# A change to a kernel

A Trainium2 kernel in raw Bass. Each change is traced through the code before it is run; then its result is given, and at the end why.

## The inputs

From the reference program:

~~~python
kernel_name = 'mk_flamingo_gated_d2_seqx_r8_b286d2'
~~~

The reference program's inputs, by name, type and shape:

~~~text
x: float32 [4, 256, 128]
ctx_512: float32 [4, 512, 64]
g_xattn: float32 [2]
g_ffn: float32 [2]
L0_xattn_Wk: float32 [128, 128]
L0_xattn_bk: float32 [128]
L0_xattn_Wq: float32 [128, 128]
L0_xattn_bq: float32 [128]
L0_xattn_Wv: float32 [128, 128]
L0_xattn_bv: float32 [128]
L0_xattn_Wck: float32 [64, 128]
L0_xattn_bck: float32 [128]
L0_xattn_Wcq: float32 [128, 128]
L0_xattn_bcq: float32 [128]
L0_xattn_Wcv: float32 [64, 128]
L0_xattn_bcv: float32 [128]
L0_xattn_Wp: float32 [128, 128]
L0_xattn_bp: float32 [128]
L0_ffn_gate_w: float32 [8, 128]
L0_ffn_wi_gate: float32 [8, 512, 128]
L0_ffn_wi_up: float32 [8, 512, 128]
L0_ffn_wo: float32 [8, 128, 512]
L1_xattn_Wq: float32 [128, 128]
L1_xattn_bq: float32 [128]
L1_xattn_Wk: float32 [64, 128]
L1_xattn_bk: float32 [128]
L1_xattn_Wv: float32 [64, 128]
L1_xattn_bv: float32 [128]
L1_ffn_Wg: float32 [8, 128]
L1_ffn_bg: float32 [8]
L1_ffn_w1: float32 [8, 256, 128]
L1_ffn_w2: float32 [8, 128, 128]
~~~

## The kernel

This version passes the check below. Parts that the changes do not touch are left out, as marked.

~~~python
import math
from contextlib import ExitStack
import concourse.bass as bass
from concourse import mybir
F32 = mybir.dt.float32
BF16 = mybir.dt.bfloat16
U32 = mybir.dt.uint32
ALU = mybir.AluOpType
ACT = mybir.ActivationFunctionType
AX = mybir.AxisListType
P = 128
BANK = 512
# ... lines 13 to 18 left out
def flamingo_gated_kernel(nc, a, out):
    B, S, D = a["x"].shape
    SC, DC = a["ctx_512"].shape[1:]
# ... lines 22 to 24 left out
    NT = B * S // P
# ... lines 26 to 29 left out
    E = a["L0_ffn_gate_w"].shape[0]
# ... lines 31 to 39 left out
    KW = S + SC
# ... lines 41 to 48 left out
    with ctx:
        def sb(name, shape, dt=F32):
            return ctx.enter_context(nc.sbuf_tensor(name, shape, dt))
        def sem(name):
            return ctx.enter_context(nc.semaphore(name))
        x_sb = sb("x_sb", [P, NT, D])
# ... lines 55 to 75 left out
        tanh_g = sb("tanh_g", [P, 4])
        gw_rows = sb("gw_rows", [E, 2, D])
        gw_t = sb("gw_t", [P, 2, E])
        ident = sb("ident", [P, P])
# ... lines 80 to 83 left out
        ones_b = sb("ones_b", [P, KW], BF16)
# ... lines 85 to 103 left out
        N_P_PARTS = P_BATCHES * 3 * XW // (2 * BANK)
        N_P_MORE = NPT - 2 * (2 * XW // BANK) - N_P_PARTS
        p_more = sb("p_more", [P, N_P_MORE * BANK])
        p_slots = [x.rearrange("p (s n) -> p s n", n=BANK)[:, i, :]
                   for x, m in ((qk[:, :, :].rearrange("p s n -> p (s n)"), 2 * XW // BANK),
                                (qk_r[:, :, :].rearrange("p s n -> p (s n)"), 2 * XW // BANK),
                                (p_more[:, :], N_P_MORE),
                                (parts[:, 0:P_BATCHES].rearrange("p b c n -> p (b c n)")[:, 0:N_P_PARTS * 2 * BANK]
                                 .bitcast(F32), N_P_PARTS)) for i in range(m)]
        ot_sb = sb("ot_sb", [P, BANK])
# ... lines 114 to 121 left out
        x1_sb = sb("x1_sb", [P, NT, D])
        c_sb = x1_sb[:, :, :].rearrange("p t (u d) -> p (t u) d", d=DC)
# ... lines 124 to 129 left out
        w_top = sb("w_top", [P, 2, NT])
# ... lines 131 to 169 left out
        hh1 = q_place(0, 2 * BANK).rearrange("p (s k) -> p s k", s=2)
# ... lines 171 to 173 left out
        got = sb("got", [P, 2, NT, D])
        bv_wide = got[:, 0, 0, :]
        k1_t = q_place(AFTER_HH + 6 * D, NC * P)
        sg = qk_r[:, :, SC:SC + BANK]
        acc = k_place(3, 0, NT * D).rearrange("p (t d) -> p t d", t=NT)
        v1 = q_place(AFTER_HH + 6 * D + NC * P, NC * D).rearrange("p (t d) -> p t d", t=NC)
        q1_t = qk[:, :, SC:SC + BANK]
        def q1_of(first, end):
            return q1_t[:, first // (BANK // P), first % (BANK // P) * P:first % (BANK // P) * P + (end - first) * P]
        raw1 = raw1_f.rearrange("p (e m d) -> p e m d", e=E, m=3)
        w1_t = k_place(0, 0, E * 3 * P).rearrange("p (e m f) -> p e m f", e=E, m=3)
        p1 = qk[:, :, 0:SC]
        p1_t = qk_r[:, :, 0:SC]
# ... lines 187 to 192 stand in the diff
        in_x = [sem(f"in_x{i}") for i in range(2)]
        in_ctx = [sem(f"in_ctx{i}") for i in range(2)]
        in_wck = sem("in_wck")
        in_wq = sem("in_wq")
        in_w = sem("in_w")
        wide_in = sem("wide_in")
        in_late = sem("in_late")
# ... lines 200 to 204 left out
        stats_in = [sem(f"stats_in{i}") for i in range(4)]
        rstd_in = [sem(f"rstd_in{i}") for i in range(4)]
        h_in = [sem(f"h_in{i}") for i in range(4)]
# ... lines 208 to 235 left out
        x1_in = sem("x1_in")
# ... lines 237 to 252 left out
        got_in = [[sem(f"got_in{s}{k}") for k in range(2)] for s in range(3)]
# ... lines 254 to 257 left out
        wt_in = [sem(f"wt_in{i}") for i in range(2)]
# ... lines 259 to 262 left out
        dn_taken = [sem(f"dn_taken{i}") for i in range(2)]
        kv1_full = sem("kv1_full")
        kv1_act = sem("kv1_act")
        q1_full = sem("q1_full")
        q1_act = sem("q1_act")
        sc1_full = sem("sc1_full")
        nm1_in = sem("nm1_in")
        p1_in = sem("p1_in")
        p1t_full = sem("p1t_full")
# ... lines 272 to 277 stand in the diff
        def linker(eng, s):
            count = [0]
            def link(ins):
                count[0] += 1
                ins.then_inc(s, 1)
                eng.wait_ge(s, count[0])
            return link
# ... lines 285 to 319 left out
        turn_at = {u[1]: i for i, u in enumerate(pass1) if u[0] == "turn"}
        turn_at[NPART - 1] = len(pass1)
        split_after = {b: max(i for i, u in enumerate(pass1) if u[0] != "turn" and u[1] == b)
# ... lines 323 to 331 left out
        NHT = TOK // BANK
        TPH = BANK // P
        EARLY = 3 * QT
        EARLY_AT = dict(rows=81, project=83, turn=89, router=91, count=94)
        BACK = ((0, 2), (2, 4), (4, 8))
        ROWS_AT, QUERIES_AT = 1, 2
        def groups_of(i):
            return {0: ((0, 2), (2, 4), (4, 8)), 1: ((0, EARLY), (EARLY, 8)), 2: BACK}.get(i, ((0, 4), (4, 8)))
        def expert_weights(e):
# ... lines 341 to 346 stand in the diff
        N_ZERO = 2
        FAR = 1.0e6
        N_CONSTS = 14
        DOWN_AFTER = 1
        KV1_BANK = [2, 3, 4, 5] * 2
        N_IN_LATE = 10
        N_IN_WCK, N_IN_WQ, N_IN_W = 2, 6, 7
        UNITS1 = [(s, e) for s in range(NHT) for e in range(E)]
        CHOOSE_AFTER, WEIGH_AFTER = 2, 3
        HALF_AFTER, ROUTER_AFTER = 1, 2
        DN_BANK = [6, 7, 1, 0]
        W_BANK = [2, 4, 5, 6]
# ... lines 359 to 365 stand in the diff
        def gate_up_bank(i, m):
            return bank(GU_BANK[i % 3] + m)[:, 0:SLOTS]
        def down_bank(e, t):
            return bank(LAST_DOWN[t] if e == E - 1 else 6)
        WEIGH_AT = 16
        def taken_after(i):
            return 0 if i < WEIGH_AFTER else min(i, 2 * (i - WEIGH_AFTER) + 1)
# ... lines 373 to 375 left out
        PIECE, TPP = BANK // LAST_PIECES, TPH // LAST_PIECES
# ... lines 377 to 416 left out
        def _(sp):
            x_in, c_in = a["x"].rearrange("b (t p) d -> p (b t) d", p=P), a["ctx_512"].rearrange("b (t p) d -> p (b t) d", p=P)
            sp.dma_start(x_sb[:, 0:QT, :], x_in[:, 0:QT, :]).then_inc(in_x[0], 16)
# ... lines 420 to 422 left out
            sp.dma_start(x_sb[:, QT:NT, :], x_in[:, QT:NT, :]).then_inc(in_x[1], 16)
            sp.dma_start(c_sb[:, CT:NC, :], c_in[:, CT:NC, :]).then_inc(in_ctx[1], 16)
            def pad(b):
                for r in (M_ROW, M_ROW + 1):
                    sp.dma_start(every(kcat, b, r), ones_b[:, :]).then_inc(pad_in[b], 16)
# ... lines 428 to 448 left out
            def load_late():
# ... lines 450 to 454 left out
                load(b1_row[:, :], a["L1_xattn_bq"].unsqueeze(0))
                for w, n in ((w1_k, "k"), (w1_v, "v")):
                    load(w[0:DC, :], a["L1_xattn_W" + n])
                    load(w[DC:DC + 1, :], a["L1_xattn_b" + n].unsqueeze(0))
                assert count[0] == N_IN_LATE, count[0]
            def load_experts(b):
                if b < 3:
                    sp.wait_ge(s2_full, 3 * H * (b + 1))
                for e in (2 * b, 2 * b + 1):
                    for m, w in enumerate(expert_weights(e)):
# ... lines 465 to 469 left out
            for n in range(NPART):
# ... lines 471 to 486 left out
                if n in (3, 4):
                    for rows, w in zero_rows[n - 3:n - 2]:
                        n_each = rows.shape[0] * rows.shape[1] // P // w
                        sp.dma_start(rows.rearrange("r d -> (r d)").rearrange("(p m w) -> p m w", p=P, w=w),
                                     zeros[:, 0:w].unsqueeze(1).to_broadcast([P, n_each, w])).then_inc(zeroed, 16)
# ... lines 492 to 510 left out
            for s, (first, end) in enumerate(BACK):
                for k in range(2):
                    sp.dma_start(got[:, k, first:end, :], back[k, :, first:end, :]).then_inc(got_in[s][k], 16)
            out_v = out.rearrange("b (t p) d -> p (b t) d", p=P)
            done_tiles = [(0, TPH)] + [(TPH + c * TPP, TPH + (c + 1) * TPP) for c in range(LAST_PIECES)]
            for n, (first, end) in enumerate(done_tiles):
                sp.wait_ge(dn_taken[1], E if n == 0 else LAST_UNIT + n)
                sp.dma_start(out_v[:, first:end, :], x_sb[:, first:end, :]).then_inc(stored, 16)
            sp.wait_ge(stored, 16 * len(done_tiles))
        @block.gpsimd
        def _(pool):
# ... lines 522 to 529 left out
            link(pool.memset(ident[:, :], 0.0))
            const(pool.affine_select(out=ident[:, :], in_=ident[:, :], pattern=[[-1, P]], compare_op=ALU.not_equal,
# ... lines 532 to 534 left out
            pool.memset(ones_b[:, :], 1.0).then_inc(zero_in, 1)
            def rstd_group(i, first, end):
                tiles = slice(first, end)
                pool.wait_ge(stats_in[i], end)
# ... lines 539 to 549 left out
            const(pool.tensor_copy(ident_b[:, :], ident[:, :]))
# ... lines 551 to 554 left out
            const(pool.affine_select(out=upto_b[:, :], in_=ones_b[:, 0:P], pattern=[[1, P]], compare_op=ALU.is_ge,
# ... lines 556 to 564 left out
            link(pool.tensor_scalar(rank_off[:, :], rank_off[:, :], CAPACITY - 0.5, float(TOK), ALU.is_ge, ALU.mult))
            const(pool.tensor_scalar(rank_off[:, :], rank_off[:, :], -1.0, None, ALU.add))
# ... lines 567 to 579 left out
            def normalise(n):
                pool.wait_ge(rec_in, n + 1)
                link(pool.tensor_tensor(o_n[:, n % 2].rearrange("p k h d -> p (k h) d"),
                                        o_sb[:, n % 2].rearrange("p k h d -> p (k h) d")[:, :, 0:HD],
                                        o_rec[:, n % 2].rearrange("p k h -> p (k h)").unsqueeze(2)
                                        .to_broadcast([P, 2 * QT * QUAD, HD]), ALU.mult))
                b, at = n // (H // QUAD), n % (H // QUAD) * QUAD * HD
                pool.tensor_tensor(y_sb[:, QT * b:QT * (b + 1), at:at + QUAD * HD],
                                   o_n[:, n % 2, 0:QT].rearrange("p t h d -> p t (h d)"),
                                   o_n[:, n % 2, QT:2 * QT].rearrange("p t h d -> p t (h d)"),
                                   ALU.add).then_inc(y_in, 1)
            def add_bias():
                pool.wait_ge(in_late, 16 * N_IN_LATE)
                pool.wait_ge(tanh_in, 1)
                link(pool.tensor_tensor(b_p[:, :], b_p[:, :], bp_v[:, :], ALU.add))
                link(pool.tensor_scalar(bp_g[:, :], b_p[:, :], tanh_g[:, 0:1], None, ALU.mult))
                pool.tensor_tensor(x1_sb[:, :, :], x_sb[:, :, :], bp_g[:, :].unsqueeze(1).to_broadcast([P, NT, D]),
                                   ALU.add).then_inc(xb_in, 1)
# ... lines 598 to 606 left out
            for n in range(SPLIT_POOL, NPART - 1):
                head = next(x for x in range(0, NHEAD, 2) if pass1_before(3 * x // 2) > split_after[n])
                split_before.setdefault(head, []).append(n)
            for head in range(NHEAD):
# ... lines 611 to 618 left out
                if head % QUAD == 1 and 3 * QUAD <= head < (TAIL + 3) * QUAD:
                    normalise(head // QUAD - 3)
# ... lines 621 to 627 left out
            pool.wait_ge(zeroed, 16 * N_ZERO)
            pool.wait_ge(put_in, 1)
            for i in range(2 * EARLY):
                if i == RSTD_PUT:
                    rstd_group(1, *groups_of(1)[1])
                put(i // 2, i % 2)
            pool.wait_ge(put_in, 2)
# ... lines 635 to 640 stand in the diff
                for t in range(NST):
                    if e == E - 1 and t > 0:
                        pool.wait_ge(dn_taken[0], E + t)
                    m = ST_ROWS[t]
                    pool.indirect_dma_start(out=rows_back[:, :],
                                            out_offset=bass.IndirectOffsetOnAxis(ap=back_at[0:m, e, t:t + 1], axis=0),
                                            in_=eo[0:m, e % 2, t, :], in_offset=None, bounds_check=last_back,
# ... lines 648 to 653 left out
        def _(act):
# ... lines 655 to 660 left out
            act.dma_start(w_ck[DC:DC + 1, :], a["L0_xattn_bck"].unsqueeze(0)).then_inc(in_wck, 16)
            for c, name in ((B_Q, "bq"), (B_CQ, "bcq"), (B_K, "bk")):
                act.dma_start(b_rows[c:c + 1, :], a["L0_xattn_" + name].unsqueeze(0)).then_inc(in_wq, 16)
            act.wait_ge(consts, 2)
            act.activation(table[:, :], half_neg[:, 0:1], ACT.Exp)
            def split_middle(b):
                act.wait_ge(rest_in, b + 1)
                act.activation(parts[:, b, 1, :], qk_r[:, b % 2, :], ACT.Copy).then_inc(mid_in, 1)
            for j, (kind, i) in enumerate(jobs):
                if j == job_at("k", 0) + 1:
                    load(w_v[:, :], a["L0_xattn_Wv"])
                    load(bv_col[:, :], a["L0_xattn_bv"].unsqueeze(1))
                    load(w_cv[0:DC, :], a["L0_xattn_Wcv"])
                    load(w_cv[DC:DC + 1, :], a["L0_xattn_bcv"].unsqueeze(0))
# ... lines 675 to 690 left out
                if kind == "ct":
                    act.activation(c_t[0:DC, i * BANK:(i + 1) * BANK], src[0:DC, :], ACT.Copy).then_inc(job_act, 1)
                elif kind == "xt":
                    act.activation(h_t[:, i * S:(i + 1) * S], src[:, 0:S], ACT.Copy).then_inc(job_act, 1)
                elif kind == "bias":
                    act.activation(b_col[:, :], src[:, 0:3], ACT.Copy).then_inc(job_act, 1)
# ... lines 697 to 704 left out
                elif kind == "bv":
                    act.activation(bp_v[:, :], src[:, 0:D], ACT.Copy).then_inc(job_act, 1)
                elif kind == "v":
                    act.activation(v_aug[:, QT * i:QT * (i + 1), :, 0:HD],
                                   src[:, 0:QT * D].rearrange("p (t h d) -> p t h d", t=QT, h=H),
                                   ACT.Copy).then_inc(job_act, 1)
                elif kind == "cv":
                    act.activation(v_aug[:, NT + CT * i:NT + CT * (i + 1), :, 0:HD],
                                   src.rearrange("p (t h d) -> p t h d", t=CT, h=H), ACT.Copy).then_inc(job_act, 1)
                else:
                    act.activation(dst[:, QW + S:XW], src[:, :], ACT.Copy).then_inc(job_act, 1)
                    if i >= SPLIT_DVE:
                        act.wait_ge(job_act, taken_count(j))
                        act.activation(parts[:, i, 0, :], dst, ACT.Copy).then_inc(high_act, 1)
            act.wait_ge(in_w, 16 * N_IN_W)
            act.activation(tanh_g[:, :], gates[:, :], ACT.Tanh).then_inc(tanh_in, 1)
            def take_values(n):
# ... lines 722 to 724 left out
                act.activation(ot_sb[:, :], bank(O_BANK), ACT.Copy).then_inc(ot_in, 1)
            act.wait_ge(parts_in, B)
            parts_under = {}
            for i in range(N_P_PARTS):
                for n in range(i * 2 * BANK // (3 * XW), ((i + 1) * 2 * BANK - 1) // (3 * XW) + 1):
                    if n not in parts_under.values():
                        parts_under[NPT - N_P_PARTS + i] = n
            def take_sums(n):
# ... lines 733 to 735 left out
                act.activation(o_sb[:, n % 2], s2_bank(ot_place[n]).rearrange("p (k h c) -> p k h c", k=2 * QT, h=QUAD)
                               [:, :, :, 0:HA], ACT.Copy).then_inc(p_in, 1)
            for u in range(3 * NHEAD):
                head, w = 2 * (u // 6) + u % 2, (S + P if u % 6 < 2 else BANK)
# ... lines 740 to 751 left out
            def take_ht(i):
                act.wait_ge(ht_full[i], 1)
                act.activation(h_t[:, 0:BANK], bank(0), ACT.Copy).then_inc(ht_act[i], 1)
# ... lines 755 to 757 left out
            def take_weights(e, j):
# ... lines 759 to 762 left out
                act.activation(w_t[e][:, j, :], bank(W_BANK[k % N_W]), ACT.Copy).then_inc(wt_in[0], 1)
            def routed_experts():
                def take_down(e):
# ... lines 766 to 768 left out
                    act.activation(eo[:, e % 2, 0:2], bank(6)[:, 0:2 * D].rearrange("p (t d) -> p t d", t=2), ACT.Copy)
                    for side in range(2):
                        ins = act.activation(eo[0:HALF, e % 2, 2, side * HALF:(side + 1) * HALF],
                                             bank(6)[side * HALF:(side + 1) * HALF, 2 * D:2 * D + HALF], ACT.Copy)
                    ins.then_inc(dn_taken[0], 1)
# ... lines 774 to 778 left out
                def take_last_down(t):
# ... lines 780 to 782 left out
                    if t < NST - 1:
                        ins = act.activation(eo[:, (E - 1) % 2, t], down_bank(E - 1, t)[:, t * D:(t + 1) * D], ACT.Copy)
                    else:
                        for side in range(2):
                            ins = act.activation(eo[0:HALF, (E - 1) % 2, 2, side * HALF:(side + 1) * HALF],
                                                 down_bank(E - 1, 2)[side * HALF:(side + 1) * HALF, 2 * D:2 * D + HALF],
                                                 ACT.Copy)
                    ins.then_inc(dn_taken[0], 1)
# ... lines 791 to 822 left out
            for j in range(2 * B):
                act.wait_ge(kv1_full, j + 1)
                src = bank(KV1_BANK[j])
                if j < B:
                    act.activation(k1_t[:, j * BANK:(j + 1) * BANK], src, ACT.Copy).then_inc(kv1_act, 1)
                else:
                    dst = v1[:, CT * (j - B):CT * (j - B + 1), :]
                    act.activation(dst, src.rearrange("p (t d) -> p t d", t=CT), ACT.Copy).then_inc(kv1_act, 1)
            routed_experts()
            act.activation(table[:, :], half_neg[:, 0:1], ACT.Exp)
            def take_weights1(e):
                act.wait_ge(tr_full[1], e + 1)
                act.activation(w1_t[:, e], bank(W1_BANK[e])[:, 0:3 * P].rearrange("p (m f) -> p m f", m=3),
                               ACT.Copy).then_inc(wt_in[1], 1)
            def take_rows(s):
                first, end = BACK[s]
                act.wait_ge(ht_full[2], s + 1)
                act.activation(h_t[:, first * P:end * P], bank(HT_BANK)[:, 0:(end - first) * P],
                               ACT.Copy).then_inc(ht_act[2], 1)
            def take_queries(s):
                first, end = BACK[s]
                act.wait_ge(q1_full, s + 1)
                act.activation(q1_of(first, end), bank(Q1_BANK)[:, 0:(end - first) * P], ACT.Identity,
                               bias=b1_col[:, :]).then_inc(q1_act, 1)
            def exp1(t):
                act.wait_ge(nm1_in, t + 1)
                if t >= 2:
                    act.wait_ge(p1t_full, t - 1)
                act.activation(p1[:, t % 2, :], bank(t % 2), ACT.Exp, bias=s1_nmax[:, t:t + 1],
                               accum_out=s1_sum[:, t:t + 1]).then_inc(p1_in, 1)
            def take_turned1(t):
                act.wait_ge(p1t_full, t + 1)
# ... lines 855 to 860 stand in the diff
            take_queries(0)
# ... lines 862 to 873 stand in the diff
        @block.vector
        def _(dve):
            link = linker(dve, dve_step)
            def permute(dst, src):
                dve.tensor_copy(dst.rearrange("k (par d pair) -> k par d pair", pair=PAIR, par=PAR),
                                src[:, :].rearrange("k (pair par d) -> k par d pair", pair=PAIR, par=PAR))\
                   .then_inc(perm_in, 1)
            def halves(s):
                return range(s * TPH, (s + 1) * TPH)
            def padded_variance(i, first, end):
                dve.tensor_scalar(ln_rstd[:, first:end], ln_mv[:, first:end, 1], EPS, None,
                                  ALU.add).then_inc(stats_in[i], end - first)
            def statistics(i, s, x):
                tiles = range(*groups_of(i)[s])
                for t in tiles:
                    ins = dve.bn_stats(ln_stats[:, t, :], x[:, t, :])
                link(ins)
                for t in tiles:
                    ins = dve.bn_aggr(ln_mv[:, t, :], ln_stats[:, t, :])
                link(ins)
                padded_variance(i, *groups_of(i)[s])
            def normalise(i, s, x):
                dve.wait_ge(rstd_in[i], s + 1)
                for t in range(*groups_of(i)[s]):
                    dve.tensor_scalar(h_sb[:, t, :], x[:, t, :], ln_mv[:, t, 0:1], ln_rstd[:, t:t + 1],
                                      ALU.subtract, ALU.mult).then_inc(h_in[i], 1)
            dve.memset(zeros[:, :], 0.0).then_inc(zero_in, 1)
            dve.wait_ge(in_x[0], 16)
            statistics(0, 0, x_sb)
            dve.wait_ge(in_wck, 16 * N_IN_WCK)
            permute(w_perm[0:DC + 1, 3, :], w_ck)
            normalise(0, 0, x_sb)
# ... lines 906 to 909 left out
            statistics(0, 1, x_sb)
# ... lines 911 to 924 left out
            statistics(0, 2, x_sb)
            normalise(0, 1, x_sb)
            dve.wait_ge(job_act, taken_count(job_at("q", 0)))
            split(0, 0, QW, False)
            normalise(0, 2, x_sb)
# ... lines 930 to 957 left out
            for i, u in enumerate(pass1):
# ... lines 959 to 984 left out
            def divide_last(n):
# ... lines 986 to 989 left out
                link(dve.tensor_tensor(o_n[:, n % 2], turned[:, :, :, 0:HD],
                                       o_rec[:, n % 2].unsqueeze(3).to_broadcast([P, 2 * QT, QUAD, HD]), ALU.mult))
                b, at = n // (H // QUAD), n % (H // QUAD) * QUAD * HD
                dve.tensor_tensor(y_sb[:, QT * b:QT * (b + 1), at:at + QUAD * HD],
                                  o_n[:, n % 2, 0:QT].rearrange("p t h d -> p t (h d)"),
                                  o_n[:, n % 2, QT:2 * QT].rearrange("p t h d -> p t (h d)"),
                                  ALU.add).then_inc(y_tail, 1)
# ... lines 997 to 1000 left out
            def add_projected(number, place, at, first, end):
                rows = x1_sb[:, first:end, :].rearrange("p t d -> p (t d)")
                dve.wait_ge(proj_full, number)
                dve.scalar_tensor_tensor(out=rows, in0=bank(place)[:, at:at + (end - first) * P], scalar=tanh_g[:, 0:1], in1=rows,
                                         op0=ALU.mult, op1=ALU.add).then_inc(x1_in, 1)
            def take_ht(i):
                dve.wait_ge(ht_full[i], 2)
                dve.tensor_copy(h_t[:, BANK:TOK], bank(1)).then_inc(ht_dve[i], 1)
            def choose(layer, group=0, first=0, end=NT):
# ... lines 1010 to 1014 left out
                else:
                    link(dve.tensor_tensor(lg[:, tiles, :], src, b_g[:, :].unsqueeze(1).to_broadcast([P, n, E]), ALU.add))
# ... lines 1017 to 1024 left out
                link(dve.tensor_tensor(pick[:, :, tiles, :],
                                       iota_e[:, :].unsqueeze(1).unsqueeze(1).to_broadcast([P, 2, n, E]),
                                       top_f[:, :, tiles].unsqueeze(3).to_broadcast([P, 2, n, E]), ALU.is_equal))
                if layer == 0:
                    dve.tensor_copy(pick_b[:, :, tiles, :], pick[:, :, tiles, :]).then_inc(pick_in, 1)
            def weigh(layer):
                dve.wait_ge(e_gap_in[layer], 1)
                link(dve.tensor_scalar(w_top[:, 1, :], e_gap[:, :], 1.0, None, ALU.add))
                link(dve.reciprocal(w_top[:, 0, :], w_top[:, 1, :]))
                link(dve.tensor_tensor(w_top[:, 1, :], w_top[:, 0, :], e_gap[:, :], ALU.mult))
            def combine():
                link(dve.scalar_tensor_tensor(out=pick[:, :, :, :].rearrange("p k t e -> p (k t) e"),
                                              in0=pick[:, :, :, :].rearrange("p k t e -> p (k t) e"),
                                              scalar=tanh_g[:, 3:4],
                                              in1=w_top[:, :, :].rearrange("p k t -> p (k t)").unsqueeze(2)
                                              .to_broadcast([P, 2 * NT, E]), op0=ALU.mult, op1=ALU.mult))
                link(dve.tensor_tensor(comb[:, :, :], pick[:, 0, :, :], pick[:, 1, :, :], ALU.add))
            def flat(x):
                return x[:, :, :].rearrange("p k t -> p (k t)")
            def route(group, first, end):
# ... lines 1045 to 1047 left out
                link(dve.scalar_tensor_tensor(out=of(slot_base), in0=of(top_f), scalar=float(SLOTS),
                                              in1=of(slot_base), op0=ALU.mult, op1=ALU.add))
                dve.wait_ge(count_full, group + 1)
                link(dve.tensor_tensor(chosen[:, :, first:end, :],
                                       bank(COUNT_BANK[group])[:, 0:2 * n * E].rearrange("p (k t e) -> p k t e", k=2, t=n),
                                       pick[:, :, first:end, :], ALU.mult))
                link(dve.tensor_reduce(of(cnt), chosen[:, :, first:end, :], AX.X, ALU.add))
                dve.tensor_scalar(of(valid), of(cnt), float(CAPACITY) + 0.5, None, ALU.is_le)
                link(dve.tensor_tensor(of(slot), of(slot_base), of(cnt), ALU.add))
                link(dve.scalar_tensor_tensor(out=of(put_f), in0=of(valid), scalar=-FAR, in1=of(slot),
                                              op0=ALU.mult, op1=ALU.add))
                link(dve.tensor_scalar(of(put_f), of(put_f), FAR, None, ALU.add))
                dve.tensor_copy(of(put_at), of(put_f)).then_inc(put_in, 1)
# ... lines 1061 to 1067 stand in the diff
                for rows, tiles in ((slice(0, P), slice(0, 2)), (slice(0, ST_ROWS[2]), slice(2, NST))):
                    number = xs[rows, :, tiles, D]
                    f, n = back_f[rows, :, tiles], tiles.stop - tiles.start
                    link(dve.tensor_scalar(f, number, 0.0, FAR, ALU.is_equal, ALU.mult))
                    link(dve.tensor_tensor(f, f, number, ALU.add))
                    link(dve.tensor_tensor(f, f, rank_off[rows, tiles].unsqueeze(1)
                                           .to_broadcast([rows.stop, E, n]), ALU.add))
                    dve.tensor_copy(back_at[rows, :, tiles], f).then_inc(back_in, 1)
            def routed_experts():
# ... lines 1077 to 1079 left out
                def hidden(i, e, f, first, end):
                    dve.wait_ge(sg_in[0], i + 1)
                    dve.tensor_tensor(hh[:, e % 2, f, first:end], gate_up_bank(i, 1)[:, 0:end - first],
                                      sg[:, i % 2, 0:end - first], ALU.mult).then_inc(hh_in[0], 1)
# ... lines 1084 to 1087 left out
                            take_rows(e + 1)
                        if f == 0 and e >= 2:
                            dve.wait_ge(dn_full[0], e - 1)
                        hidden(NF0 * e + f, e, f, 0, SLOTS)
                    if e == 0:
                        ways_back()
                dve.wait_ge(dn_full[0], E - 2)
# ... lines 1095 to 1106 stand in the diff
                    at = s * TPH + t
                    return dve.scalar_tensor_tensor(out=x_sb[:, at, :] if e == E - 1 else acc[:, at, :],
                                                    in0=bank(DN_BANK[(n + c) % 4])[:, t * P:(t + 1) * P],
                                                    scalar=comb[:, at, e:e + 1],
                                                    in1=x1_sb[:, at, :] if e == 0 else acc[:, at, :],
                                                    op0=ALU.mult, op1=ALU.add)
                def take_down(n):
                    s, e = UNITS1[n]
                    dve.wait_ge(dn_full[1], n + 1)
                    if e > 0:
                        dve.wait_ge(dn_taken[1], n)
                    for t in range(TPH):
                        ins = add_down(n, t)
                    ins.then_inc(dn_taken[1], 1)
                for i in range(LAST_UNIT):
# ... lines 1122 to 1124 left out
                    dve.tensor_tensor(hh1[:, i % 2, :], bank(3 + 2 * (i % 2)), sg[:, i % 2, :],
                                      ALU.mult).then_inc(hh_in[1], 1)
                    if i == 0:
                        normalise(3, 1, x1_sb)
# ... lines 1129 to 1138 left out
                for c in range(LAST_PIECES):
                    cols = slice(c * PIECE, (c + 1) * PIECE)
                    dve.wait_ge(sg_in[1], n + c + 1)
                    dve.tensor_tensor(hh1[:, n % 2, cols], bank(3 + 2 * ((n + c) % 2))[:, cols], sg[:, n % 2, cols],
                                      ALU.mult).then_inc(hh_in[1], 1)
                    if c == 0:
                        take_down(n - 1)
                dve.wait_ge(dn_taken[1], n)
                for c in range(LAST_PIECES):
# ... lines 1148 to 1150 left out
                    ins.then_inc(dn_taken[1], 1)
# ... lines 1152 to 1162 left out
            dve.wait_ge(x1_in, 2)
            statistics(1, 0, x1_sb)
            divide_last(TAIL + 1)
            normalise(1, 0, x1_sb)
# ... lines 1167 to 1177 left out
            dve.wait_ge(x1_in, 3)
            statistics(1, 1, x1_sb)
            normalise(1, 1, x1_sb)
# ... lines 1181 to 1188 left out
            def row_statistics(t):
                dve.wait_ge(x3_in, t + 1)
                ins = dve.bn_stats(ln_stats[:, t, :], x1_sb[:, t, :])
                if t % TPH == TPH - 1:
                    link(ins)
                    for n in range(t + 1 - TPH, t + 1):
                        ins = dve.bn_aggr(ln_mv[:, n, :], ln_stats[:, n, :])
                    link(ins)
# ... lines 1197 to 1202 stand in the diff
                    row_statistics(t - 1)
                if t % TPH == TPH - 1:
                    row_statistics(t)
            def reciprocal1(t):
# ... lines 1207 to 1230 stand in the diff
                    normalise(3, 0, x1_sb)
            add_values(NT - 1)
            dense_experts()
        @block.tensor
        def _(pe):
            pe.wait_ge(consts, 1)
            def project(j):
# ... lines 1238 to 1242 left out
                if kind == "xt":
                    for t in range(QT * i, QT * i + QT):
                        pe.wait_ge(h_in[0], t + 1)
                        ins = pe.transpose(dst[:, (t % QT) * P:(t % QT + 1) * P], h_sb[:, t, :], ident[:, :])
                elif kind == "ct":
                    pe.wait_ge(in_ctx[min(i, 1)], 16)
                    for t in range(4 * i, 4 * i + 4):
                        ins = pe.transpose(dst[0:DC, (t % 4) * P:(t % 4 + 1) * P], c_sb[:, t, :], ident[:, :])
                elif kind == "bias":
                    pe.wait_ge(perm_in, 5)
                    ins = pe.transpose(dst[:, 0:3], b_perm[:, :], ident[0:3, 0:3])
# ... lines 1254 to 1293 left out
            def pass1_unit(i):
# ... lines 1295 to 1309 left out
                if kind != "cross":
                    w = BANK // heads
                    for turn in range(2):
                        for n in range(heads):
                            for par in range(PAR):
                                rows = slice(64 * par, 64 * par + 64)
                                shift = slice(64 * (1 + par - turn), 64 * (1 + par - turn) + P)
                                pe.matmul(bank(first + par)[:, (n + 1) * w - P:(n + 1) * w], ident_w[rows, shift],
                                          mask_w[rows, shift], start=(turn == 0 and n == 0), stop=False,
                                          skip_group_check=True)
                for n in range(heads):
                    for par in range(PAR):
                        half = slice(64 * par, 64 * par + 64)
                        q, k = qcat[half, b, heads * g + n], kcat[half, b, heads * g + n]
# ... lines 1324 to 1326 left out
                        elif kind == "late":
                            ins = pe.matmul(dst[:, n * S:(n + 1) * S], q[:, P:S], k[:, 0:S], start=False, stop=True,
                                            skip_group_check=True)
                        else:
                            ins = pe.matmul(dst[:, n * P:(n + 1) * P], q[:, 0:P], k[:, 0:P], start=False, stop=True,
                                            skip_group_check=True)
                ins.then_inc(s1_full, 1)
            def scores2(step):
# ... lines 1335 to 1341 left out
                for c in range(2):
                    for par in range(PAR):
                        half = slice(64 * par, 64 * par + 64)
                        dst, q, k = s2_bank(s2_place[2 * step + par]), qcat[half, b, g], kcat[half, b, g]
# ... lines 1346 to 1355 left out
            def values(n, r, heads=range(QUAD)):
# ... lines 1357 to 1368 left out
                for j in heads:
# ... lines 1370 to 1379 left out
                    ins = pe.matmul(bank(o_bank(n))[32 * j:32 * j + HA, cols], v_aug[:, v, h, :], p,
                                    start=r in (0, 2), stop=r in (1, ROUNDS - 1), skip_group_check=True)
                if r == ROUNDS - 1 and heads[-1] == QUAD - 1:
                    ins.then_inc(pv_done, 1)
            def turn_values(n):
# ... lines 1385 to 1394 left out
                for k in range(2 * QT):
                    ins = pe.transpose(dst[:, k * P:(k + 1) * P], ot_sb[:, k * P:(k + 1) * P], ident[:, :])
# ... lines 1397 to 1410 left out
            def turn_rows(src, ready, full, place, first, end):
                for t in range(first, end):
                    ready(t)
                    ins = pe.transpose(bank(place)[:, (t - first) * P:(t - first + 1) * P], src[:, t, :], ident[:, :])
# ... lines 1415 to 1420 left out
            def h_ready(t):
                pe.wait_ge(h_in[1], t + 1)
# ... lines 1423 to 1434 left out
            def count_rows(group, first, end):
# ... lines 1436 to 1438 left out
                pe.matmul(dst, upto_b[:, :], pick_b[:, :, first:end, :], start=True, stop=False, skip_group_check=True)
                for d in range(1, end):
                    skip = max(d - first, 0)
                    ins = pe.matmul(dst[:, :, skip:n, :], ones_b[:, 0:P], pick_b[:, :, first + skip - d:end - d, :],
                                    start=False, stop=(d == end - 1), skip_group_check=True)
                ins.then_inc(count_full, 1)
            def route_early(step):
                if step == EARLY_AT["rows"]:
# ... lines 1447 to 1449 left out
                    for layer in range(2):
                        pe.transpose(bank(1)[:, GW_AT + layer * E:GW_AT + (layer + 1) * E], gw_rows[:, layer, :],
                                     ident[0:E, 0:E])
                    pe.transpose(bank(1)[:, GW_AT + 2 * E:GW_AT + 2 * E + 1], b1_row[:, :], ident[0:1, 0:1])
# ... lines 1454 to 1486 left out
            def transpose_weights(e, j):
# ... lines 1488 to 1490 left out
                if k >= N_W:
                    pe.wait_ge(wt_in[0], k - N_W + 1)
                for f in range(NF0):
                    ins = pe.transpose(bank(W_BANK[k % N_W])[:, f * P:(f + 1) * P], raw[e][:, j, f, :], ident[:, :])
# ... lines 1495 to 1507 left out
            def transpose_half(i, s):
                for t in range(TPH):
                    pe.wait_ge(h_in[i], s * TPH + t + 1)
                    ins = pe.transpose(bank(s)[:, t * P:(t + 1) * P], h_sb[:, s * TPH + t, :], ident[:, :])
                ins.then_inc(ht_full[i], 1)
            def router():
                for t in range(NT):
                    pe.wait_ge((ht_act if t < TPH else ht_dve)[3], 1)
# ... lines 1516 to 1518 left out
            def routed_experts():
                def transpose_rows(e):
# ... lines 1521 to 1523 left out
                    for t in range(NST):
                        m = ST_ROWS[t]
                        ins = pe.transpose(bank(7)[:, t * P:t * P + m], xs[0:m, e, t, 0:D], ident[0:m, 0:m])
                    ins.then_inc(xt_full, 1)
                def go_down(e):
                    pe.wait_ge(wt_in[0], 3 * (e + 1))
                    if e > 0:
                        pe.wait_ge(dn_taken[0], e)
# ... lines 1532 to 1536 left out
                    for f in range(NF0):
                        for side in range(2):
                            first = f * P + side * HALF
                            ins = pe.matmul(down_bank(e, 2)[side * HALF:(side + 1) * HALF, 2 * D:2 * D + HALF],
                                            hh[:, e % 2, f, 2 * P:SLOTS], w_t[e][:, 2, first:first + HALF],
                                            start=(f == 0), stop=(f == NF0 - 1), skip_group_check=True)
# ... lines 1543 to 1548 left out
                def last_down(t):
                    e = E - 1
                    pe.wait_ge(hh_in[0], NF0 * (e + t + 1))
                    pe.wait_ge(dn_taken[0], e + (t == 2))
                    dst = down_bank(e, t)
                    for f in range(NF0):
# ... lines 1555 to 1557 left out
                        else:
                            for side in range(2):
                                first = f * P + side * HALF
                                ins = pe.matmul(dst[side * HALF:(side + 1) * HALF, 2 * D:2 * D + HALF],
                                                hh[:, e % 2, f, 2 * P:SLOTS], w_t[e][:, 2, first:first + HALF],
                                                start=(f == 0), stop=(f == NF0 - 1), skip_group_check=True)
# ... lines 1564 to 1579 left out
                for e in range(E - 1):
                    for f in range(NF0):
                        i = NF0 * e + f
                        if f == 0:
                            pe.wait_ge(wt_in[0], max(3 * e + 2, W_LAST[2] + 1))
# ... lines 1585 to 1587 left out
                        if i == 1:
                            pe.wait_ge(wt_in[0], 3 * E)
# ... lines 1590 to 1598 left out
            def dense_experts():
                def go_down(n):
                    s, e = UNITS1[n]
                    pe.wait_ge(hh_in[1], n + 1)
                    if n >= 4:
                        pe.wait_ge(dn_taken[1], n - 3)
                    if n < 4 and DN_BANK[n] == LG_BANK[1][0]:
                        pe.wait_ge(gap_in[1], 1)
                    for t in range(TPH):
# ... lines 1608 to 1610 left out
                for i, (s, e) in enumerate(UNITS1[:LAST_UNIT]):
# ... lines 1612 to 1617 left out
                    for m in range(2):
                        ins = pe.matmul(bank(2 + 2 * (i % 2) + m), w1_t[:, e, m, :],
                                        h_t[:, s * BANK:(s + 1) * BANK], start=True, stop=True)
# ... lines 1621 to 1630 left out
                for c in range(LAST_PIECES):
                    first = s * BANK + c * PIECE
# ... lines 1633 to 1638 left out
                for c in range(LAST_PIECES):
                    pe.wait_ge(hh_in[1], n + c + 1)
                    pe.wait_ge(dn_taken[1], n + c - 3)
# ... lines 1642 to 1651 left out
            def context(j):
                if j >= 4:
                    pe.wait_ge(kv1_act, j - 3)
                elif KV1_BANK[j] in W_LAST:
                    pe.wait_ge(wt_in[0], W_LAST[KV1_BANK[j]] + 1)
# ... lines 1657 to 1661 left out
                        tok = (CT * (j - B) + c) * P
                        ins = pe.matmul(dst[:, c * P:(c + 1) * P], c_t[:, tok:tok + P], w1_v[:, :],
                                        start=True, stop=True)
                ins.then_inc(kv1_full, 1)
            for j in range(2 * B):
                context(j)
            routed_experts()
# ... lines 1669 to 1682 stand in the diff
                    pe.wait_ge(ht_act[2], s)
                for t in range(first, end):
                    pe.wait_ge(h_in[2], t + 1)
                    ins = pe.transpose(bank(HT_BANK)[:, (t - first) * P:(t - first + 1) * P], h_sb[:, t, :], ident[:, :])
                ins.then_inc(ht_full[2], 1)
            def queries1(s):
                first, end = BACK[s]
# ... lines 1690 to 1692 left out
                pe.matmul(bank(Q1_BANK)[:, 0:(end - first) * P], w1_q[:, :], h_t[:, first * P:end * P],
                          start=True, stop=True).then_inc(q1_full, 1)
            def scores1(t):
                pe.wait_ge(q1_act, next(s + 1 for s, (first, end) in enumerate(BACK) if t < end))
                if t >= 2:
                    pe.wait_ge(p1_in, t - 1)
                b = t // QT
                pe.matmul(bank(t % 2), q1_of(t, t + 1), k1_t[:, b * SC:(b + 1) * SC],
                          start=True, stop=True).then_inc(sc1_full, 1)
            def values1(t):
# ... lines 1703 to 1726 stand in the diff
            queries1(1)
            for t in range(NT):
                if 0 < t < NT - 1:
                    scores1(t + 1)
                pe.wait_ge(p1_in, t + 1)
                if t >= 2:
# ... lines 1733 to 1738 stand in the diff
                if t == QUERIES_AT:
                    queries1(2)
                if t >= 1:
                    values1(t - 1)
                if t == ROWS_AT:
                    turn_back(2)
            transpose_half(3, 0)
# ... lines 1746 to 1768 left out
~~~

## The check

Each version is built for the chip and then run in the instruction-level simulator with its race detector on. The run must end, and the outputs must be finite and agree with the reference within bounds. A version can fail by a data race, a semaphore race, a deadlock, NaN or inf, wrong values, a read of memory that it has not written, or a refusal by the build. The simulator fills memory that was never written with NaN and refuses most reads of bytes that still belong to an earlier tile.

## Change 1, to the kernel above

~~~diff
--- before.py
+++ after.py
@@ -187,6 +187,8 @@
         s1_nmax = sb("s1_nmax", [P, NT])
         s1_sum = sb("s1_sum", [P, NT])
         s1_rec = sb("s1_rec", [P, NT])
+        def diagonals(k, half):
+            return (p1, p1_t)[half][:, k, :].rearrange("p (t m) -> p t m", m=P)
         psum = ctx.enter_context(nc.psum_tensor("psum", [P, 8 * BANK], F32))
         def bank(i, n=1):
             return psum[:, i * BANK:(i + n) * BANK]
@@ -272,6 +274,10 @@
         p1t_in = sem("p1t_in")
         o1_full = sem("o1_full")
         stored = sem("stored")
+        weighed = sem("weighed")
+        diag_in = sem("diag_in")
+        sum_full = sem("sum_full")
+        x2_in = sem("x2_in")
         dve_step = sem("dve_step")
         act_step = sem("act_step")
         pool_step = sem("pool_step")
@@ -341,6 +347,9 @@
             return [a["L0_ffn_wi_gate"][e].rearrange("(n f) d -> f n d", f=P),
                     a["L0_ffn_wi_up"][e].rearrange("(n f) d -> f n d", f=P),
                     a["L0_ffn_wo"][e].rearrange("d (n f) -> d n f", f=P)]
+        def back_sums(s):
+            blocks = psum[:, :].rearrange("p (t d) -> p t d", d=D)
+            return blocks[:, SUM_BANK[s] * TPH - BACK[s][0]:, :]
         block = ctx.enter_context(nc.Block())
         O_BANK = 7
         TAKE_AT = 9
@@ -359,7 +368,8 @@
         N_W = len(W_BANK)
         W_LAST = {b: max(k for k in range(3 * E) if W_BANK[k % N_W] == b) for b in W_BANK}
         HT_BANK, Q1_BANK = 7, 6
-        W1_BANK = [2, 3, 4, 5] * 2
+        W1_BANK = [(2, 0, 1)[e % 3] for e in range(E)]
+        SUM_BANK = [4, 3, 5]
         LAST_DOWN = [6, 7, 6]
         LAST_DOWN_AFTER = 2
         GU_BANK = [2, 4, 0]
@@ -635,6 +645,12 @@
             for t in range(EARLY, NT):
                 for k in range(2):
                     put(t, k)
+            pool.wait_ge(weighed, 1)
+            for half in range(2):
+                for k in range(2):
+                    pool.tensor_tensor(diagonals(k, half), ident[:, :].unsqueeze(1).to_broadcast([P, TPH, P]),
+                                       w_top[:, k, half * TPH:(half + 1) * TPH].unsqueeze(2).to_broadcast([P, TPH, P]),
+                                       ALU.mult).then_inc(diag_in, 1)
             pool.wait_ge(back_in, 2)
             for e in range(E):
                 pool.wait_ge(dn_taken[0], e + 1)
@@ -855,6 +871,10 @@
                 if t >= 2:
                     act.wait_ge(o1_full, t - 1)
                 act.activation(p1_t[:, t % 2, :], bank(2 + t % 2), ACT.Copy).then_inc(p1t_in, 1)
+            def take_sums1(s):
+                first, end = BACK[s]
+                act.wait_ge(h_in[2], end)
+                act.activation(x_sb[:, first:end, :], back_sums(s)[:, first:end, :], ACT.Copy).then_inc(x2_in, 1)
             for e in range(E):
                 take_weights1(e)
             take_rows(0)
@@ -862,12 +882,15 @@
             take_rows(1)
             exp1(0)
             take_queries(1)
+            take_sums1(0)
+            take_sums1(1)
             for t in range(NT):
                 if t + 1 < NT:
                     exp1(t + 1)
                 take_turned1(t)
                 if t == ROWS_AT:
                     take_rows(2)
+                    take_sums1(2)
                 if t == QUERIES_AT:
                     take_queries(2)
             dense_experts()
@@ -1061,7 +1084,7 @@
             def weigh_routed():
                 weigh(0)
                 link(dve.tensor_tensor(flat(w_top), flat(w_top), flat(valid), ALU.mult))
-                link(dve.tensor_scalar(flat(w_top), flat(w_top), tanh_g[:, 2:3], None, ALU.mult))
+                dve.tensor_scalar(flat(w_top), flat(w_top), tanh_g[:, 2:3], None, ALU.mult).then_inc(weighed, 1)
             def ways_back():
                 for e in range(E):
                     dve.wait_ge(xs_in[e], 16 * 2)
@@ -1095,12 +1118,6 @@
                 for t in range(NST):
                     for f in range(NF0):
                         hidden(NF0 * (E - 1 + t) + f, E - 1, f, t * P, t * P + ST_ROWS[t])
-            def add_back(s, k):
-                dve.wait_ge(got_in[s][k], 16)
-                for t in range(*BACK[s]):
-                    ins = dve.scalar_tensor_tensor(out=x_sb[:, t, :], in0=got[:, k, t, :], scalar=w_top[:, k, t:t + 1],
-                                                   in1=(x_sb if k else x1_sb)[:, t, :], op0=ALU.mult, op1=ALU.add)
-                link(ins)
             def dense_experts():
                 def add_down(n, t, c=0):
                     s, e = UNITS1[n]
@@ -1197,6 +1214,7 @@
                     padded_variance(3, t + 1 - TPH, t + 1)
             def add_values(t):
                 dve.wait_ge(o1_full, t + 1)
+                dve.wait_ge(x2_in, next(s + 1 for s, (first, end) in enumerate(BACK) if t < end))
                 dve.scalar_tensor_tensor(out=x1_sb[:, t, :], in0=bank(4 + t % 2)[:, 0:D], scalar=s1_rec[:, t:t + 1],
                                          in1=x_sb[:, t, :], op0=ALU.mult, op1=ALU.add).then_inc(x3_in, 1)
                 if t % TPH > 0:
@@ -1207,24 +1225,20 @@
                 dve.wait_ge(p1_in, t + 1)
                 link(dve.reciprocal(s1_rec[:, t:t + 1], s1_sum[:, t:t + 1]))
                 link(dve.tensor_tensor(s1_rec[:, t:t + 1], s1_rec[:, t:t + 1], tanh_g[:, 1:2], ALU.mult))
-            for k in range(2):
-                add_back(0, k)
-            statistics(2, 0, x_sb)
-            for k in range(2):
-                add_back(1, k)
-            normalise(2, 0, x_sb)
-            statistics(2, 1, x_sb)
-            add_back(2, 0)
-            normalise(2, 1, x_sb)
-            add_back(2, 1)
+            def back_statistics(s):
+                dve.wait_ge(sum_full, s + 1)
+                statistics(2, s, back_sums(s))
+            back_statistics(0)
+            normalise(2, 0, back_sums(0))
+            back_statistics(1)
+            normalise(2, 1, back_sums(1))
+            back_statistics(2)
             max1(0)
-            statistics(2, 2, x_sb)
+            normalise(2, 2, back_sums(2))
             for t in range(NT):
                 if t + 1 < NT:
                     max1(t + 1)
                 reciprocal1(t)
-                if t == 0:
-                    normalise(2, 2, x_sb)
                 if t >= 1:
                     add_values(t - 1)
                 if t == NT - 2:
@@ -1669,14 +1683,27 @@
             pe.wait_ge(raw1_in, 16 * 3)
             pe.wait_ge(wt_in[0], 3 * E)
             def turn_weights1(e):
-                if e >= 4:
-                    pe.wait_ge(wt_in[1], e - 3)
+                if e >= 3:
+                    pe.wait_ge(wt_in[1], e - 2)
                 for m in range(3):
                     ins = pe.transpose(bank(W1_BANK[e])[:, m * P:(m + 1) * P], raw1[:, e, m, :], ident[:, :])
                 ins.then_inc(tr_full[1], 1)
             def unread(n):
                 for _ in range(n):
-                    pe.matmul(bank(0), ones_b[:, 0:P], ones_b[:, 0:BANK], start=True, stop=True)
+                    pe.matmul(bank(Q1_BANK), ones_b[:, 0:P], ones_b[:, 0:BANK], start=True, stop=True)
+            def begin_sums():
+                pe.wait_ge(x1_in, 3)
+                for s, (first, end) in enumerate(BACK):
+                    for t in range(first, end):
+                        pe.matmul(back_sums(s)[:, t, :], ident[:, :], x1_sb[:, t, :], start=(t == first), stop=False,
+                                  skip_group_check=True)
+            def add_back(s, k):
+                pe.wait_ge(got_in[s][k], 16)
+                for t in range(*BACK[s]):
+                    ins = pe.matmul(back_sums(s)[:, t, :], diagonals(k, t // TPH)[:, t % TPH, :], got[:, k, t, :],
+                                    start=False, stop=(k == 1), skip_group_check=True)
+                if k == 1:
+                    ins.then_inc(sum_full, 1)
             def turn_back(s):
                 first, end = BACK[s]
                 if s > 0:
@@ -1703,24 +1730,31 @@
                 pe.wait_ge(p1t_in, t + 1)
                 if t >= 2:
                     pe.wait_ge(x3_in, t - 1)
+                else:
+                    pe.wait_ge(x2_in, (1, len(BACK))[t])
                 for c in range(CT):
                     ins = pe.matmul(bank(4 + t % 2)[:, 0:D], p1_t[:, t % 2, c * P:(c + 1) * P], v1[:, CT * (t // QT) + c, :],
                                     start=(c == 0), stop=(c == CT - 1))
                 ins.then_inc(o1_full, 1)
             for e in range(E):
                 turn_weights1(e)
+            pe.wait_ge(dn_taken[0], E + 2)
+            begin_sums()
+            pe.wait_ge(diag_in, 4)
+            add_back(0, 0)
+            unread(1)
+            add_back(0, 1)
+            unread(2)
+            add_back(1, 0)
+            add_back(1, 1)
+            pe.wait_ge(stats_in[2], 2)
             unread(4)
-            pe.wait_ge(got_in[0][0], 16)
-            unread(7)
-            pe.wait_ge(stats_in[2], 2)
-            unread(5)
             pe.wait_ge(rstd_in[2], 1)
-            unread(3)
-            pe.wait_ge(dn_taken[0], E + 2)
+            unread(1)
             turn_back(0)
-            unread(2)
+            add_back(2, 0)
             queries1(0)
-            unread(2)
+            add_back(2, 1)
             scores1(0)
             turn_back(1)
             scores1(1)
@@ -1733,6 +1767,8 @@
                     pe.wait_ge(p1t_in, t - 1)
                 elif t == 0:
                     pe.wait_ge(wt_in[1], E)
+                else:
+                    pe.wait_ge(x2_in, 2)
                 for c in range(CT):
                     ins = pe.transpose(bank(2 + t % 2)[:, c * P:(c + 1) * P], p1[:, t % 2, c * P:(c + 1) * P], ident[:, :])
                 ins.then_inc(p1t_full, 1)
~~~

### Trace

1. Hunks in order.
 - `diagonals(k, half)` views `p1` or `p1_t` (slot k, 4 blocks of 128).
 - New semaphores: `weighed`, `diag_in`, `sum_full`, `x2_in`.
 - `back_sums(s)` views PSUM in 128-column blocks.
 - `W1_BANK` goes from 2,3,4,5 to 2,0,1. `SUM_BANK = [4, 3, 5]`.
 - Pool: wait on `weighed`, then four products that increment `diag_in`.
 - ACT: `take_sums1` copies PSUM sums to `x_sb` and increments `x2_in`.
 - DVE: `weigh_routed` ends with `.then_inc(weighed, 1)`; `add_back` is removed; statistics and normalise read PSUM; `add_values` waits on `x2_in`.
 - PE: `turn_weights1` reuses banks after 3; `unread` goes to bank 6; `begin_sums` and `add_back` are new; `values1` and the turn at t=1 wait on `x2_in`.

2. Shapes. `BACK` ends at 8, so NT=8; TPH=4; D=128. `blocks` is [P, 32, 128]. For s=0 the offset is 16, so t=0,1 give blocks 16,17 (bank 4). For s=1 it is 12-2=10, so t=2,3 give 12,13 (bank 3). For s=2 it is 20-4=16, so t=4..7 give 20..23 (bank 5). No sum straddles a bank.

3. Accumulation flags. Does the second tile lose its start value? `start=(t == first)` clears the bank's bits on the first tile. Tile two has `start=False` on clear bits, so it overwrites and sets them. Both `add_back` passes then add. The Trainium skill's PSUM page states this per bank and quadrant: one `first_mm` in the bank, disjoint columns. Between `begin_sums` and the end of `add_back(2, 1)` PE writes only banks 6 (`unread`, `queries1(0)`) and 7 (`turn_back(0)`), so nothing clears bits in 3, 4 or 5.

4. Arithmetic. `out = diag.T @ got` gives w_top[p,k,t]*got[p,k,t,:]. Tile t uses half t//4, block t%4: t=0 gives p1 block 0, t=5 gives p1_t block 1, t=7 gives p1_t block 3. Pool fills half from `w_top[:, k, half*4:(half+1)*4]`. The base is `ident` times `x1_sb`, equal to the removed `in1=x1_sb`. A matmul mixes partitions, so a NaN row in `got` would spread through 0*NaN. Rows of `back` without a writer are covered by the zero DMAs (`pool.wait_ge(zeroed, 16 * N_ZERO)`), and the old product with weight 0 would have carried NaN as well.

5. `x1_sb` ready? `pe.wait_ge(x1_in, 3)` matches the value DVE uses before `statistics(1, 1, x1_sb)`, which covers tiles 6,7. Its next writer is `add_values(0)`, after `o1_full` from later PE work.

6. Banks 3, 4, 5 free at `begin_sums`? Gate/up uses banks 0 to 5. `last_down(2)` waits for every `hh_in`, so DVE and, through `sg`, ACT have finished reading. `pe.wait_ge(wt_in[0], 3 * E)` frees the weight banks. `pe.wait_ge(dn_taken[0], E + 2)` comes next: E-1 ordinary takes plus 3 last ones equals E+2, so banks 6 and 7 are free before `unread` and `turn_back`.

7. `turn_weights1`: e=3 reuses bank 2 of e=0 and waits `wt_in[1]` 1; e=7 reuses bank 0 of e=4 and waits 5. Correct. Could `scores1(0)` overwrite bank 0 while ACT still reads weights there? It waits `q1_act` 1, incremented by `take_queries(0)`, which follows all `take_weights1` calls; ScalarE's queue is strict FIFO. The turn into bank 2 keeps `wait_ge(wt_in[1], E)`.

8. Reuse of the diagonal memory. `exp1(0)` writes p1[:,0] after `nm1_in` 1, hence after `scores1(0)`, which PE issues after `add_back(2, 1)`; matmuls complete in program order. `take_turned1(0)` writes p1_t[:,0] after `p1t_full` 1, later still. Slots 1 follow in the same way.

9. Earlier contents of that memory. `p_slots` sit in qk and qk_r. Pool writes after `weighed`, which needs `valid` for all tiles, hence both routing groups, the projection and all attention values. `sg` and `q1_t` start at column SC, so they do not overlap. Some buffer definitions are left out (131 to 169), so another alias cannot be checked.

10. DVE and ACT on the same sums. `take_sums1(s)` waits `h_in[2]` at 2, 4, 8, after both the statistics and normalise of those tiles, so the two engines never read one bank together. Then `values1(0)` in bank 4 waits `x2_in` 1, the turn at t=1 in bank 3 waits 2, and `values1(1)` in bank 5 waits 3. For t=2, 3 the existing `x3_in` waits protect the banks. `add_values` waits 1,1,2,2,3,3,3,3.

11. Cycle at t=1? PE needs `p1_in` 2 (ACT `exp1(1)`, t=0) and `x2_in` 2 (ACT before its loop, `h_in[2]` 4, from `normalise(2, 1)`). Then it turns, does `values1(0)` and `turn_back(2)`, which needs `h_in[2]` 8. DVE reaches `normalise(2, 2)` after `back_statistics(2)` (PE: `add_back(2, 1)`) and `max1(0)` (PE: `scores1(0)`). ACT finishes `take_turned1(1)`, `take_rows(2)`, `take_sums1(2)`; PE's `values1(1)` comes at t=2. No cycle.

12. First trips: `back_statistics(0)` needs `sum_full` 1, given before PE waits `stats_in[2]` 2. `add_back(1, *)` waits only for `got` loads. `rstd_in[2]` comes from Pool, whose call is left out; it already served `normalise(2, 0)`.

13. Pool now waits on `weighed` before any return scatter. If `weigh_routed` ran after DVE's `routed_experts`, ACT's reuse of `eo[:, e % 2]` could wait on a scatter that waits on DVE. The call is left out (1181 to 1188 or 1084 to 1087), as is the use of `WEIGH_AT = 16`. Lines 1084 to 1087 must hold two `for` lines and the `if` over `take_rows(e + 1)`, leaving little room there. Early weighing before `routed_experts()` has no cycle. This remains open; no printed line shows one.

14. Lost link on the last `w_top` write: its readers are now Pool, after `weighed`. `weigh(1)` rewrites `w_top` long after `diag_in` reached PE and `sum_full` reached DVE. Removed `got_in` waits reappear in PE's `add_back`.

15. Operands: Pool products are SBUF only; `p1` is fp32 scratch. DVE reads one PSUM tensor in each `bn_stats` and `tensor_scalar`. ACT reads PSUM and writes SBUF. All legal.

16. Forecast: the printed lines order every new access. The riskiest is the early Pool write into `p1`/`p1_t`, closed against later writers by `scores1(0)` following `add_back(2, 1)`. The remaining risk is a hang through the unseen place of `weigh_routed`, or an unseen alias. A pass is expected.

Verdict before the run: it passes the check (chance of passing: 75 in 100).

### Result

The version passed the check. It also gave the right result on a Trainium2 chip.

## Why change 1 passed

A near version failed with a data race:

~~~text
PsumBankConflict: PSUM bank conflict (core 0): DVE READ(psum) and the earlier PE WRITE(psum) both use PSUM bank 4, partitions 0-31, and nothing orders them: the earlier instruction is PE instruction #1866 and engine DVE is only synchronized with PE instructions through #1860.
Prior Instruction I-4960 :  PE Matmult out=[dt.float32@psum_set+2432:[[4096, 128], [1, 128]]] in=[dt.float32@got_set+1408:[[2048, 128], [1, 128]], dt.float32@qk_set+1664:[[2560, 128], [1, 128]]] start_tensor_calc=False stop_tensor_calc=True tile_size=(128, 128) tile_position=(0, 0)  update:S[sum_full]++1
[cut]
~~~

From that version to this one (the hunks that bear on the fault; 4 others are left out):

~~~diff
--- before.py
+++ after.py
@@ -348,6 +348,7 @@
                     a["L0_ffn_wi_up"][e].rearrange("(n f) d -> f n d", f=P),
                     a["L0_ffn_wo"][e].rearrange("d (n f) -> d n f", f=P)]
-        def back_sums():
-            return bank(4, 2).rearrange("p (t d) -> p t d", d=D)
+        def back_sums(s):
+            blocks = psum[:, :].rearrange("p (t d) -> p t d", d=D)
+            return blocks[:, SUM_BANK[s] * TPH - BACK[s][0]:, :]
         block = ctx.enter_context(nc.Block())
         O_BANK = 7
@@ -368,6 +369,6 @@
         W_LAST = {b: max(k for k in range(3 * E) if W_BANK[k % N_W] == b) for b in W_BANK}
         HT_BANK, Q1_BANK = 7, 6
-        W1_BANK = [2, 3, 0, 1] * 2
-        SUM_BANK = 4
+        W1_BANK = [(2, 0, 1)[e % 3] for e in range(E)]
+        SUM_BANK = [4, 3, 5]
         LAST_DOWN = [6, 7, 6]
         LAST_DOWN_AFTER = 2
@@ -873,16 +874,15 @@
             def take_sums1(s):
                 first, end = BACK[s]
-                act.wait_ge(sum_full, s + 1)
-                act.activation(x_sb[:, first:end, :], back_sums()[:, first:end, :], ACT.Copy).then_inc(x2_in, 1)
+                act.wait_ge(h_in[2], end)
+                act.activation(x_sb[:, first:end, :], back_sums(s)[:, first:end, :], ACT.Copy).then_inc(x2_in, 1)
             for e in range(E):
                 take_weights1(e)
-            take_sums1(0)
             take_rows(0)
             take_queries(0)
-            take_sums1(1)
             take_rows(1)
             exp1(0)
             take_queries(1)
-            take_sums1(2)
+            take_sums1(0)
+            take_sums1(1)
             for t in range(NT):
                 if t + 1 < NT:
@@ -1227,17 +1228,16 @@
             def back_statistics(s):
                 dve.wait_ge(sum_full, s + 1)
-                statistics(2, s, back_sums())
+                statistics(2, s, back_sums(s))
             back_statistics(0)
-            normalise(2, 0, back_sums())
+            normalise(2, 0, back_sums(0))
             back_statistics(1)
-            normalise(2, 1, back_sums())
+            normalise(2, 1, back_sums(1))
             back_statistics(2)
             max1(0)
+            normalise(2, 2, back_sums(2))
             for t in range(NT):
                 if t + 1 < NT:
                     max1(t + 1)
                 reciprocal1(t)
-                if t == 0:
-                    normalise(2, 2, back_sums())
                 if t >= 1:
                     add_values(t - 1)
@@ -1694,11 +1694,12 @@
             def begin_sums():
                 pe.wait_ge(x1_in, 3)
-                for t in range(NT):
-                    pe.matmul(back_sums()[:, t, :], ident[:, :], x1_sb[:, t, :], start=(t % TPH == 0), stop=False,
-                              skip_group_check=True)
+                for s, (first, end) in enumerate(BACK):
+                    for t in range(first, end):
+                        pe.matmul(back_sums(s)[:, t, :], ident[:, :], x1_sb[:, t, :], start=(t == first), stop=False,
+                                  skip_group_check=True)
             def add_back(s, k):
                 pe.wait_ge(got_in[s][k], 16)
                 for t in range(*BACK[s]):
-                    ins = pe.matmul(back_sums()[:, t, :], diagonals(k, t // TPH)[:, t % TPH, :], got[:, k, t, :],
+                    ins = pe.matmul(back_sums(s)[:, t, :], diagonals(k, t // TPH)[:, t % TPH, :], got[:, k, t, :],
                                     start=False, stop=(k == 1), skip_group_check=True)
                 if k == 1:
~~~

The easiest place to break is the overlap of DVE reading finished sums while PE still adds later ones. `SUM_BANK = [4, 3, 5]` with `back_sums(s)` keeps the groups in separate banks. After `sum_full` reaches 1, DVE reads bank 4 while `add_back(1, 0)` and `add_back(1, 1)` write bank 3; group 2 writes bank 5.

The near version used `bank(4, 2)`, which put tiles 0 to 3 in bank 4. The message decodes exactly: `psum_set+2432` is block 19, bank 4, tile 3; `got_set+1408` is k=1, t=3. So PE #1866 is the last matmul of `add_back(1, 1)`. Counting back over two matmuls each for `add_back(1, 1)`, `add_back(1, 0)` and `unread(2)` gives #1860 as the end of `add_back(0, 1)`, the `sum_full` value of 1. The DVE read is likely in `back_statistics(0)` or `normalise(2, 0)`; the message does not name it. Disjoint columns do not help: the skill's PSUM page and the message both count the conflict by bank and 32-partition quadrant.

ACT is a third party. In the near version `take_sums1` waited only on `sum_full`, so it could read beside DVE; now `act.wait_ge(h_in[2], end)` puts it after DVE's normalise. That pair alone was not run.

The trace in hindsight. The forecast was right. Steps 2 and 10 carry it: the banks 4, 3, 5 and the `h_in[2]` waits at 2, 4, 8. Neither step states the deciding case, that DVE reads group 0 while PE adds group 1; step 3 treats the separate groups only as a matter of accumulation flags, and step 16 puts the top risk on the Pool write instead. Step 13's hang doubt and step 9's alias doubt rested on left-out lines; the pass settles the hang, and shows no alias fault in the simulator or in the chip's result. Step 13's count of hidden lines follows from the indentation of the printed ones, but not the place of `weigh_routed`; steps 6 and 12 lean on left-out `sg` and Pool code.

To carry over. When partial sums move into PSUM and one engine reads finished groups while PE still accumulates others, map each group to its bank and check every overlapping pair by bank and quadrant, two readers on different engines included; disjoint columns are not enough.
